# A change to a kernel

A Trainium2 kernel in raw Bass. Each change is traced through the code before it is run; then its result is given, and at the end why.

## The inputs

From the reference program:

~~~python
kernel_name = 'mk_adaln_ffn_d1_seqx_r4_0e0580'
~~~

The reference program's inputs, by name, type and shape:

~~~text
x: float32 [128, 64, 512]
cond_1024: float32 [128, 256]
L0_cond_W3: float32 [256, 512]
L0_cond_b3: float32 [512]
L0_cond_W2: float32 [512, 512]
L0_cond_b2: float32 [512]
L0_ffn_gate_w: float32 [64, 512]
L0_ffn_w_gate: float32 [64, 512, 352]
L0_ffn_w_up: float32 [64, 512, 352]
L0_ffn_w_down: float32 [64, 352, 512]
L0_ffn_sw_gate: float32 [512, 704]
L0_ffn_sw_up: float32 [512, 704]
L0_ffn_sw_down: float32 [704, 512]
~~~

## The kernel

This version passes the check below. Parts that the changes do not touch are left out, as marked.

~~~python
import concourse.bass as bass
from concourse import mybir
from contextlib import ExitStack
F32 = mybir.dt.float32
F32R = mybir.dt.float32r
I32 = mybir.dt.int32
ALU = mybir.AluOpType
ACT = mybir.ActivationFunctionType
AX = mybir.AxisListType.X
P = 128
TOPK = 6
CAP = 64
EXP_UNDERFLOW = -87.3365447
TAKEN = 5.0
SENTINEL = 1.0
def adaln_moe_ffn_kernel(nc, x, cond, W3, b3, W2, b2, gate_w, w_gate, w_up, w_down,
                         sw_gate, sw_up, sw_down, out):
    B, N, D = x.shape
    T = B * N
    Q = cond.shape[1]
    E, _, I = w_gate.shape
    IS = sw_gate.shape[1]
    CH = 512
    NCH = T // CH
    J = CH // P
    KC = D // P
    QC = Q // P
    BPT = P // N
    BPC = CH // N
    NT = IS // P
    TAIL = IS - NT * P
    KT = NT + 1
    GT = 2 * NT + 1
    ROW = D + E
    IT = -(-I // P)
    ITAIL = I - (IT - 1) * P
    NP = E // 2
    NR = CAP // 8
    ND = NCH // 2
    PPC = NP // ND
    assert P == 2 * CAP and N == CAP and TAIL == P // 2 and B == P and E == 64 and NP == PPC * ND and PPC == 4
    xf = x.rearrange("b n d -> (b n) d")
    of = out
    table = nc.dram_tensor("table", [T + CAP, ROW], F32, kind="Internal").ap()
    hT = nc.dram_tensor("hT", [ND, P, KC * CH], F32, kind="Internal").ap()
    def chunk_of(v):
        return 2 * v + 1 if v < ND else 2 * (v - ND)
    ctx = ExitStack()
    with ctx:
        arena_bytes = 207 * 1024 + 512
        ctx.enter_context(nc.sbuf_tensor("arena", [P, arena_bytes // 4], F32))
        base = nc.sbuf_base - arena_bytes
        class Place:
            def __init__(self, at):
                self.at = at
            def __call__(self, name, shape, dt=F32):
                n = 4
                for s in shape[1:]:
                    n *= s
                t = nc.alloc_sbuf_tensor_at(name, shape, dt, offset=self.at)
                self.at += -(-n // 32) * 32
                assert self.at <= base + arena_bytes, (name, self.at - base)
                return t
        def sem(name):
            return ctx.enter_context(nc.semaphore(name))
# ... lines 66 to 77 left out
        outst = keep("outst", [P, 2, D])
# ... lines 79 to 150 left out
        bank = [ctx.enter_context(nc.psum_tensor(f"bank{i}", [P, 512], F32)) for i in range(8)]
        class Sems:
# ... lines 153 to 200 left out
            down_taken = sem("down_taken")
# ... lines 202 to 212 left out
            edown_filled = sem("edown_filled")
            y_ready = sem("y_ready")
            x_kept = sem("x_kept")
            added = sem("added")
        s = Sems
        stage_loaded = [sem(f"stage_loaded{n}") for n in range(3)]
        x_loaded = [sem(f"x_loaded{n}") for n in range(2)]
        scores_stored = [sem(f"scores_stored{n}") for n in range(2)]
        xr_loaded = [sem(f"xr_loaded{n}") for n in range(2)]
        out_stored = [sem(f"out_stored{n}") for n in range(2)]
        gathered = [sem(f"gathered{n}") for n in range(3)]
        gate_in = [[sem(f"gate_in{n}_{e}") for e in range(2)] for n in range(2)]
        up_in = [[sem(f"up_in{n}_{e}") for e in range(2)] for n in range(2)]
        down_in = [sem(f"down_in{e}") for e in range(2)]
        def wait(eng, semaphore, value):
            if value > 0:
                eng.wait_ge(semaphore, value)
# ... lines 230 to 233 left out
        def stage_view(n, k, w):
            return stage[n % 3][:, 0:k * w].rearrange("p (k w) -> p k w", k=k)
        pieces = [([(w2v, stage_view(0, KC, D))], [(w2h[:, :, :], w2l[:, :, :], stage_view(0, KC, D))])]
        for src, at in ((sgv, 0), (suv, 1)):
# ... lines 238 to 253 left out
        SPLITS = splits_before[len(pieces)]
        assert (GT + J) % 3 == 0
        def xm_tile(t, j):
            return t[:, :, j * P:(j + 1) * P]
        def xm_place(n, j):
            return (prod if n % 2 == 1 and j >= 2 else xm)[:, j % 2, :]
        def logits_bank(n):
            return bank[3] if n % 2 == 0 else bank[6]
        def sums_after(p):
            return 2 * (p + 1) + 2 * min((p + 1) // PPC, ND - 1)
        def down_place(v, j):
            return outst2[:, j % 2, :] if v >= ND and j >= 2 else outst[:, j % 2, :]
        MERGE_STEPS = 1 + 2 * NR
        ROUTE_STEPS = 6
        LAST = NCH - 1
        block = ctx.enter_context(nc.Block())
        @block.sync
        def _(sp):
            def load_x(n):
                if n >= 2:
                    sp.wait_ge(s.xt_filled, J * (n - 1))
                sp.dma_start(x32[:, n % 2, :, :],
                             xf[n * CH:(n + 1) * CH, :].rearrange("(j p) d -> p j d", p=P)).then_inc(x_loaded[n % 2], 16)
            def keep_x(n):
                sp.dma_start(of[n * CH:(n + 1) * CH, :].rearrange("(p r) d -> p (r d)", p=P),
                             xf[n * CH:(n + 1) * CH, :].rearrange("(p r) d -> p (r d)", p=P)).then_inc(s.x_kept, 16)
            def store_hT(u):
                sp.wait_ge(s.cond_taken, KC * (2 * u + 1))
                sp.dma_start(hT[u], h32[:, :, :].rearrange("p k t -> p (k t)")).then_inc(s.hT_stored, 16)
            def load_hT(u):
                sp.wait_ge(s.hT_stored, 16 * (u + 1))
                if u == 0:
                    sp.wait_ge(s.rows_filled, KC * NCH)
                sp.wait_ge(s.hh_ready, KC * (NCH + u))
                sp.wait_ge(s.hl_ready, KC * (NCH + u))
                sp.dma_start(h32[:, :, :].rearrange("p k t -> p (k t)"), hT[u]).then_inc(s.h_loaded, 16)
            def store_rows(n):
                sp.wait_ge(s.rows_taken, KC * (n + 1))
                sp.dma_start(table[n * CH:(n + 1) * CH, 0:D].rearrange("(j p) r -> p j r", p=P),
                             hrow[:, :, :]).then_inc(s.rows_stored, 16)
            def store_scores(n):
                sp.wait_ge(s.scores_ready, n + 1)
                sp.dma_start(table[n * CH:(n + 1) * CH, D:ROW].rearrange("(j p) r -> p j r", p=P),
                             sc[:, n % 2, :, :]).then_inc(scores_stored[n % 2], 16)
            def load_xr(v, j):
                wait(sp, out_stored[j % 2], 16 * (2 * v + j // 2))
                if v == 0 and j < 2:
                    sp.wait_ge(s.stage_split_l, SPLITS)
                at = chunk_of(v) * CH + j * P
                sp.dma_start(outst[:, j % 2, :], xf[at:at + P, :]).then_inc(xr_loaded[j % 2], 16)
            def store_out(v, j):
                sp.wait_ge(s.down_taken, J * v + j + 1)
                at = chunk_of(v) * CH + j * P
                sp.dma_start(of[at:at + P, :], outst[:, j % 2, :]).then_inc(out_stored[j % 2], 16)
            gv = w_gate.rearrange("e (p kc) n -> e p (kc n)", kc=KC)
            uv = w_up.rearrange("e (p kc) n -> e p (kc n)", kc=KC)
            def load_gate(p):
                wait(sp, s.egate_filled, p - 1)
                for e in range(2):
                    sp.dma_start(wg[p % 2][e][:, :], gv[p + NP * e]).then_inc(gate_in[p % 2][e], 16)
            def load_up(p):
                wait(sp, s.eup_filled, p - 1)
                for e in range(2):
                    sp.dma_start(wu[p % 2][e][:, :], uv[p + NP * e]).then_inc(up_in[p % 2][e], 16)
            def load_down(p):
                wait(sp, s.edown_filled, p)
                for e in range(2):
                    src = w_down[p + NP * e]
                    sp.dma_start(wd[e][:, 0:IT - 1, :],
                                 src[0:(IT - 1) * P, :].rearrange("(i p) d -> p i d", p=P)).then_inc(down_in[e], 16)
                    sp.dma_start(wd[e][0:ITAIL, IT - 1, :], src[(IT - 1) * P:I, :]).then_inc(down_in[e], 16)
# ... lines 325 to 330 left out
            def load_piece(n):
                if n >= 3:
                    sp.wait_ge(s.stage_split_l, splits_before[n - 2])
                for src, dst in pieces[n][0]:
                    sp.dma_start(dst, src).then_inc(stage_loaded[n % 3], 16)
# ... lines 336 to 341 left out
            sp.dma_start(table[T:T + CAP, :], zrows[:, 0:ROW]).then_inc(s.pads_stored, 16)
            sp.dma_start(of[T:T + CAP, :], zrows[:, 0:D]).then_inc(s.pads_stored, 16)
            load_piece(3)
            load_piece(4)
# ... lines 346 to 378 left out
            load_hT(0)
            sp.wait_ge(s.cond_filled, KC * NCH)
            load_gate(0)
            load_up(0)
            sp.wait_ge(s.logits_filled, NCH)
            load_gate(1)
            load_up(1)
            sp.wait_ge(s.rows_stored, 16 * NCH)
            for n in range(2):
                sp.wait_ge(scores_stored[n], 16 * ND)
            load_down(0)
            v = ND - 1
            store_out(v, 0)
            load_xr(v, 2)
            store_out(v, 1)
            load_xr(v, 3)
            store_out(v, 2)
            store_out(v, 3)
            for p in range(NP):
                if p > 0:
                    load_down(p)
                if p + 2 < NP:
                    load_gate(p + 2)
                    load_up(p + 2)
                if p % PPC == 1 and p // PPC + 1 < ND:
                    load_hT(p // PPC + 1)
            for q in range(2):
                sp.wait_ge(out_stored[q], 32 * ND)
            sp.wait_ge(s.x_kept, 16 * ND)
            sp.wait_ge(s.pads_stored, 32)
            sp.wait_ge(s.added, 16 * (2 * NP + 2 * ND))
        @block.gpsimd
        def _(pool):
            nc.gpsimd.memset(ident[:, :], 0.0).then_inc(s.consts_ident, 1)
            pool.wait_ge(s.consts_ident, 1)
            nc.gpsimd.affine_select(out=ident[:, :], in_=ident[:, :], compare_op=ALU.not_equal, fill=1.0, base=0,
                                    pattern=[[-1, P]], channel_multiplier=1).then_inc(s.consts_ident, 1)
            nc.gpsimd.iota(tokrank[:, :], pattern=[[-P, T // P]], base=T, channel_multiplier=-1,
                           allow_small_or_imprecise_dtypes=True).then_inc(s.slotno_ready, 1)
            nc.gpsimd.iota(slot_no[:, :], pattern=[[0, 2], [1, CAP]], base=0, channel_multiplier=0,
                           allow_small_or_imprecise_dtypes=True).then_inc(s.slotno_ready, 1)
            for n, (_, parts) in enumerate(pieces):
                for k, (h_part, l_part, src) in enumerate(parts):
                    pool.wait_ge(s.stage_split_h, splits_before[n] + k + 1)
                    nc.gpsimd.tensor_tensor(l_part, src, h_part.bitcast(F32),
                                            ALU.subtract).then_inc(s.stage_split_l, 1)
            def gather(p):
                wait(pool, s.y_ready, p - 2)
                nc.gpsimd.indirect_dma_start(
                    out=hg[p % 3][:, :], out_offset=None, in_=table,
                    in_offset=bass.IndirectOffsetOnAxis(ap=idx_pair[:, p:p + 1], axis=0)).then_inc(gathered[p % 3], 16)
            def after_sums(count):
                wait(pool, s.added, 16 * count)
            def scatter(p):
                for e, idx in ((0, idx_pair[0:CAP, p:p + 1]), (1, idx_hi[:, p:p + 1])):
                    pool.wait_ge(s.y_ready, p + 1)
                    after_sums(sums_after(p) - 2 + e)
                    nc.gpsimd.indirect_dma_start(
                        out=of, out_offset=bass.IndirectOffsetOnAxis(ap=idx, axis=0),
                        in_=ysc[p % 3][e * CAP:(e + 1) * CAP, :], in_offset=None,
                        compute_op=ALU.add).then_inc(s.added, 16)
            def add_out(v, half):
                pool.wait_ge(s.down_taken, J * v + 2 * half + 2)
                after_sums(sums_after(PPC * (v - ND) + PPC - 2 if v < 2 * ND - 1 else NP - 1))
                at = chunk_of(v) * CH + 2 * half * P
                nc.gpsimd.dma_start(of[at:at + 2 * P, :].rearrange("(j p) d -> p j d", p=P),
                                    (outst2 if half else outst)[:, :, :],
                                    accum_op=ALU.add).then_inc(s.added, 16)
            pool.wait_ge(s.slots_ready, 1)
            pool.wait_ge(s.rows_stored, 16 * NCH)
            for n in range(2):
                pool.wait_ge(scores_stored[n], 16 * ND)
            pool.wait_ge(s.pads_stored, 32)
            pool.wait_ge(s.xt_filled, J * NCH)
            for p in range(3):
                gather(p)
            for q in range(2):
                pool.wait_ge(out_stored[q], 32 * ND)
            pool.wait_ge(s.x_kept, 16 * ND)
            for p in range(NP):
                pool.wait_ge(s.y_ready, p + 1)
                if p + 3 < NP:
                    gather(p + 3)
                scatter(p)
                if (p % PPC == PPC - 2 and p < NP - 2) or p == NP - 1:
                    for half in range(2):
                        add_out(ND + p // PPC, half)
            pool.wait_ge(s.added, 16 * (2 * NP + 2 * ND))
        @block.scalar
        def _(act):
            def copy(o, i):
                return nc.scalar.activation(o, i, ACT.Copy)
            def split_xm(n, j):
                if j == 0:
                    wait(act, s.cond_filled, KC * n)
                act.wait_ge(s.xm_ready, J * n + j + 1)
                copy(xm_tile(xmh, j), xm_place(n, j).rearrange("p (k t) -> p k t", k=KC)).then_inc(s.xmh_ready, 1)
            def take_cond(n, oc):
# ... lines 477 to 479 left out
                if oc == 0:
                    wait(act, s.lraw_filled, n)
                    wait(act, s.gu_filled, GT * (n // 2))
                    wait(act, s.hT_stored, 16 * ((n + 1) // 2))
                nc.scalar.activation(h32[:, oc, :], bank[5 + oc % 2][:, :], ACT.Relu,
# ... lines 485 to 487 left out
            def take_rows(n, oc):
                if oc == 0:
                    wait(act, s.rows_stored, 16 * n)
                act.wait_ge(s.rows_filled, KC * n + oc + 1)
                copy(hrow[:, :, oc * P:(oc + 1) * P],
                     bank[7][:, :].rearrange("p (j f) -> p j f", j=J)).then_inc(s.rows_taken, 1)
            def take_lraw(n):
                act.wait_ge(s.lraw_filled, n + 1)
                wait(act, s.logits_filled, n)
                copy(lsb[:, :], bank[5][:, :]).then_inc(s.lraw_taken, 1)
            def exp_scores(n):
                act.wait_ge(s.z_ready, n + 1)
                wait(act, s.scores_ready, n)
                nc.scalar.activation(ez[:, :, :], z[:, :, :], ACT.Exp).then_inc(s.exp_ready, 1)
            def silu(v, i):
                t = min(2 * i, GT - 1)
                act.wait_ge(s.gu_filled, GT * v + t + 1)
                wait(act, s.al_ready, KT * v + i - 1)
                m = TAIL if i == NT else P
                nc.scalar.activation(prod[0:m, i % 2, :], bank[t % 3][0:m, :], ACT.Silu).then_inc(s.silu_ready, 1)
            def split_a(v, i):
                if i == 0:
                    wait(act, s.down_filled, J * v)
                    if v == 0:
                        act.wait_ge(s.stage_split_l, SPLITS)
                act.wait_ge(s.prod_ready, KT * v + i + 1)
                m = TAIL if i == NT else P
                copy(ah[0:m, i, :], prod[0:m, i % 2, :]).then_inc(s.ah_ready, 1)
            def split_piece(n):
                act.wait_ge(stage_loaded[n % 3], 16 * loads_before[n])
                for h_part, _, src in pieces[n][1]:
                    copy(h_part, src).then_inc(s.stage_split_h, 1)
# ... lines 520 to 602 left out
            for i in range(ND):
                body(i)
            def split_h(u):
                act.wait_ge(s.h_loaded, 16 * (u + 1))
                act.wait_ge(s.gu_filled, GT * (ND + u))
                for k in range(KC):
                    copy(hh[:, k, :], h32[:, k, :]).then_inc(s.hh_ready, 1)
            def take_rowsT(p):
                if p < NP:
                    act.wait_ge(s.rowsT_filled, p + 1)
                    copy(hgt[:, :, :], bank[5][:, :].rearrange("p (k t) -> p k t", k=KC)).then_inc(s.rowsT_ready, 1)
            def silu_expert(p):
                act.wait_ge(s.egate_filled, p + 1)
                wait(act, s.eact_ready, p)
                nc.scalar.activation(esilu[:, :], bank[3][:, 0:I], ACT.Silu).then_inc(s.esilu_ready, 1)
            def unit(u):
                v, p = ND + u, PPC * u
                silu(v, 0)
                split_a(v, 0)
                if u == 0:
                    take_rowsT(0)
                silu(v, 1)
                silu_expert(p)
                split_a(v, 1)
                silu(v, 2)
                take_rowsT(p + 1)
                split_a(v, 2)
                silu(v, 3)
                silu_expert(p + 1)
                split_a(v, 3)
                silu(v, 4)
                take_rowsT(p + 2)
                split_a(v, 4)
                silu(v, 5)
                split_a(v, 5)
                silu_expert(p + 2)
                take_rowsT(p + 3)
                split_h(u + 1)
                silu_expert(p + 3)
                take_rowsT(p + 4)
            def last_unit():
                v, p = 2 * ND - 1, NP - PPC
                silu(v, 0)
                split_a(v, 0)
                silu_expert(p)
                silu(v, 1)
                take_rowsT(p + 1)
                split_a(v, 1)
                silu(v, 2)
                silu_expert(p + 1)
                split_a(v, 2)
                take_rowsT(p + 2)
                silu(v, 3)
                silu_expert(p + 2)
                split_a(v, 3)
                take_rowsT(p + 3)
                silu(v, 4)
                split_a(v, 4)
                silu_expert(p + 3)
                silu(v, 5)
                split_a(v, 5)
            split_h(0)
            for u in range(ND - 1):
                unit(u)
            last_unit()
        @block.vector
        def _(dve):
            def lower(o, full, high):
                return nc.vector.tensor_tensor(o, full, high.bitcast(F32), ALU.subtract)
            def take_xt(n, j):
                def xt(q):
                    return bank[3 + q][:, :].rearrange("p (k b t) -> p k b t", k=KC, b=BPT)
                def xm4(q):
                    return xm_place(n, j + q).rearrange("p (k b t) -> p k b t", k=KC, b=BPT)
                def of_batches(t, q):
                    at = n * BPC + (j + q) * BPT
                    return t[:, :, at:at + BPT]
                def spread(t):
                    return t.unsqueeze(3).to_broadcast([P, KC, BPT, N])
# ... lines 682 to 690 left out
                for q in range(2):
# ... lines 692 to 694 left out
                    if n % 2 == 0:
                        wait(dve, s.xml_ready, J * (n - (1 if j < 2 else 0)) + q + 1)
                    elif j < 2:
                        dve.wait_ge(s.xml_ready, J * (n - 1) + q + 3)
# ... lines 699 to 706 left out
            def split_xm(n, j):
                dve.wait_ge(s.xmh_ready, J * n + j + 1)
                lower(xm_tile(xml, j), xm_place(n, j).rearrange("p (k t) -> p k t", k=KC),
                      xm_tile(xmh, j)).then_inc(s.xml_ready, 1)
            def split_h(n, oc):
                dve.wait_ge(s.hh_ready, KC * n + oc + 1)
                lower(hl[:, oc, :], h32[:, oc, :], hh[:, oc, :]).then_inc(s.hl_ready, 1)
            def product(v, i):
                t = min(2 * i + 1, GT - 1)
                dve.wait_ge(s.gu_filled, GT * v + t + 1)
                dve.wait_ge(s.silu_ready, KT * v + i + 1)
                m, up0 = (TAIL, TAIL) if i == NT else (P, 0)
                nc.vector.tensor_tensor(prod[0:m, i % 2, :], bank[t % 3][up0:up0 + m, :], prod[0:m, i % 2, :],
                                        ALU.mult).then_inc(s.prod_ready, 1)
            def split_a(v, i):
                dve.wait_ge(s.ah_ready, KT * v + i + 1)
                if i < NT:
                    lower(al[:, i, :], prod[:, i % 2, :], ah[:, i, :]).then_inc(s.al_ready, 1)
                else:
                    lower(ah[TAIL:P, NT, :], prod[0:TAIL, i % 2, :], ah[0:TAIL, NT, :]).then_inc(s.al_ready, 1)
            def take_down(v, j):
                dve.wait_ge(s.down_filled, J * v + j + 1)
                if v < ND:
                    dve.wait_ge(xr_loaded[j % 2], 16 * (2 * v + j // 2 + 1))
                    nc.vector.tensor_tensor(outst[:, j % 2, :], bank[(GT + j) % 3][:, :], outst[:, j % 2, :],
                                            ALU.add).then_inc(s.down_taken, 1)
                else:
                    u = v - ND
                    if u > 0:
                        dve.wait_ge(s.added, 16 * (sums_after(PPC * (u - 1) + PPC - 2) + 2))
                    elif j < 2:
                        dve.wait_ge(out_stored[j % 2], 32 * ND)
                    nc.vector.tensor_copy(down_place(v, j), bank[(GT + j) % 3][:, :]).then_inc(s.down_taken, 1)
            step = [0]
            def link(op):
                step[0] += 1
                op.then_inc(s.route_step, 1)
                dve.wait_ge(s.route_step, step[0])
# ... lines 745 to 765 left out
            def score(n):
                dve.wait_ge(s.exp_ready, n + 1)
                link(nc.vector.reduce_sum(ssum[:, :], ez[:, :, :], AX))
                link(nc.vector.reciprocal(rsum[:, :], ssum[:, :]))
                wait(dve, scores_stored[n % 2], 16 * (n // 2))
                nc.vector.tensor_tensor(sc[:, n % 2, :, :], ez[:, :, :],
                                        rsum[:, :].unsqueeze(2).to_broadcast([P, J, E]),
                                        ALU.mult).then_inc(s.scores_ready, 1)
            def take_ranksT(i):
                dve.wait_ge(s.ranksT_filled, i + 1)
                wait(dve, s.merge_step, MERGE_STEPS * i)
                nc.vector.tensor_copy(cand[:, CAP:CAP + CH], bank[7][:, :]).then_inc(s.merge_step, 1)
            def merge(i, r):
                eight = first[:, 8 * r:8 * r + 8]
# ... lines 780 to 786 left out
            def merges(i, rounds):
                for r in rounds:
                    merge(i, r)
# ... lines 790 to 880 left out
            def combine():
                done = [0]
                def then(op):
                    done[0] += 1
                    op.then_inc(s.final_step, 1)
                    dve.wait_ge(s.final_step, done[0])
                dve.wait_ge(s.merge_step, MERGE_STEPS * ND)
                nc.vector.tensor_copy(both[:, 0:CAP], first[0:E, :])
# ... lines 889 to 894 left out
            def slot_ranks():
                done = [0]
                def then(op):
                    done[0] += 1
                    op.then_inc(s.rank_step, 1)
                    dve.wait_ge(s.rank_step, done[0])
                for half in range(2):
                    op = nc.vector.tensor_copy(firstp[:, half * CAP:(half + 1) * CAP], final[half * NP:(half + 1) * NP, :])
                then(op)
                then(nc.vector.scalar_tensor_tensor(out=slotp[:, :], in0=firstp[:, :], scalar=0.0, in1=slot_no[:, :],
                                                    op0=ALU.is_equal, op1=ALU.mult))
                nc.vector.tensor_tensor(slotp[:, :], slotp[:, :], firstp[:, :], ALU.subtract).then_inc(s.rank_step, 1)
            def slot_rows():
                dve.wait_ge(s.slots_filled, 1)
                nc.vector.tensor_scalar(idx_pair[:, :], bank[5][:, 0:NP], float(T), None, ALU.add)
                nc.vector.tensor_scalar(idx_hi[:, :], bank[5][0:CAP, NP:2 * NP], float(T), None,
                                        ALU.add).then_inc(s.slots_ready, 1)
# ... lines 912 to 937 left out
            for i in range(ND):
                body(i)
            def product_expert(p):
                dve.wait_ge(s.esilu_ready, p + 1)
                dve.wait_ge(s.eup_filled, p + 1)
                wait(dve, s.eactT_filled, p)
                nc.vector.tensor_tensor(eact[:, :], bank[4][:, 0:I], esilu[:, :], ALU.mult).then_inc(s.eact_ready, 1)
            def take_eactT(p):
                dve.wait_ge(s.eactT_filled, p + 1)
                wait(dve, s.edown_filled, p)
                nc.vector.tensor_copy(eactT[:, 0:IT - 1, :],
                                      bank[7][:, 0:(IT - 1) * P].rearrange("p (i t) -> p i t", t=P))
                nc.vector.tensor_copy(eactT[0:ITAIL, IT - 1, :],
                                      bank[7][0:ITAIL, (IT - 1) * P:IT * P]).then_inc(s.eactT_ready, 1)
            def scale_y(p):
                if p < 0:
                    return
                dve.wait_ge(s.edown_filled, p + 1)
                if p >= 3:
                    dve.wait_ge(s.added, 16 * sums_after(p - 3))
                for e in range(2):
                    rows = slice(e * CAP, (e + 1) * CAP)
                    at = D + e * NP + p
                    op = nc.vector.tensor_scalar(ysc[p % 3][rows, :], bank[6][rows, :],
                                                 hg[p % 3][rows, at:at + 1], None, ALU.mult)
                op.then_inc(s.y_ready, 1)
            def unit(u):
                v, p = ND + u, PPC * u
                product(v, 0)
                split_a(v, 0)
                scale_y(p - 1)
                product_expert(p)
                product(v, 1)
                split_a(v, 1)
                take_eactT(p)
                product(v, 2)
                split_a(v, 2)
                scale_y(p)
                product_expert(p + 1)
                product(v, 3)
                split_a(v, 3)
                take_eactT(p + 1)
                product(v, 4)
                product(v, 5)
                split_a(v, 4)
                split_a(v, 5)
                scale_y(p + 1)
                product_expert(p + 2)
                take_down(v, 0)
                take_eactT(p + 2)
                for k in range(KC):
                    split_h(NCH + u + 1, k)
                take_down(v, 1)
                take_down(v, 2)
                scale_y(p + 2)
                product_expert(p + 3)
                take_down(v, 3)
                take_eactT(p + 3)
            def last_unit():
                v, p = 2 * ND - 1, NP - PPC
                product(v, 0)
                split_a(v, 0)
                scale_y(p - 1)
                product_expert(p)
                take_eactT(p)
                product(v, 1)
                split_a(v, 1)
                scale_y(p)
                product_expert(p + 1)
                product(v, 2)
                take_eactT(p + 1)
                split_a(v, 2)
                scale_y(p + 1)
                product_expert(p + 2)
                product(v, 3)
                take_eactT(p + 2)
                split_a(v, 3)
                product(v, 4)
                split_a(v, 4)
                scale_y(p + 2)
                product_expert(p + 3)
                product(v, 5)
                split_a(v, 5)
                take_eactT(p + 3)
                take_down(v, 0)
                scale_y(p + 3)
                for j in range(1, J):
                    take_down(v, j)
            for u in range(ND - 1):
                unit(u)
            last_unit()
        @block.tensor
        def _(pe):
            def three(o, st_h, st_l, mv_h, mv_l, first_mm, last_mm):
                nc.tensor.matmul(o, st_h, mv_h, start=first_mm, stop=False)
                nc.tensor.matmul(o, st_h, mv_l, start=False, stop=False)
                return nc.tensor.matmul(o, st_l, mv_h, start=False, stop=last_mm)
            def transpose_x(n, j):
                if j == 0:
# ... lines 1037 to 1043 left out
            def cond_tile(n, oc):
# ... lines 1045 to 1048 left out
                if oc == 1:
                    wait(pe, s.z_ready, n if n % 2 == 0 else n - 1)
                wait(pe, s.cond_taken, KC * n + oc - 1)
                for k in range(KC):
# ... lines 1053 to 1077 left out
            def logits(n):
# ... lines 1079 to 1086 left out
                op.then_inc(s.logits_filled, 1)
            def gu_tile(v, t):
                if t == 0:
                    h = KC * (2 * v + 2) if v < ND else KC * (NCH + v - ND + 1)
                    pe.wait_ge(s.hh_ready, h)
                    pe.wait_ge(s.hl_ready, h)
                if t < 3:
                    wait(pe, s.down_taken, J * (v - 1) + t + 2 if v > 0 else 0)
                else:
                    u = t - 3
                    if u % 2 == 0:
                        pe.wait_ge(s.silu_ready, KT * v + u // 2 + 1)
                    else:
                        pe.wait_ge(s.prod_ready, KT * v + u // 2 + 1)
                for k in range(KC):
                    op = three(bank[t % 3][:, :], gu[:, t, 0, k, :], gu[:, t, 1, k, :], hh[:, k, :], hl[:, k, :],
                               k == 0, k == KC - 1)
                op.then_inc(s.gu_filled, 1)
            def ranksT(i):
# ... lines 1106 to 1113 left out
                op.then_inc(s.ranksT_filled, 1)
            def down_tile(v, j):
                if j == 0 and v == 0:
                    pe.wait_ge(s.stage_split_l, SPLITS)
                if j == 3:
                    pe.wait_ge(s.down_taken, J * v + 1)
                o = bank[(GT + j) % 3][:, :]
                t = slice(j * P, (j + 1) * P)
                for k in range(NT):
                    if j == 0:
                        pe.wait_ge(s.al_ready, KT * v + k + 1)
                        if k == 0:
                            pe.wait_ge(s.silu_ready, KT * v + NT)
                    three(o, ah[:, k, t], al[:, k, t], sdh[:, k, :], sdl[:, k, :], k == 0, False)
                if j == 0:
                    pe.wait_ge(s.al_ready, KT * (v + 1))
                nc.tensor.matmul(o, ah[:, NT, t], sdh[:, NT, :], start=False, stop=False)
                op = nc.tensor.matmul(o, ah[:, NT, t], sdl[:, NT, :], start=False, stop=True)
                op.then_inc(s.down_filled, 1)
# ... lines 1133 to 1215 left out
            for i in range(ND):
                body(i)
            def rowsT(p):
                if p >= NP:
                    return
                pe.wait_ge(gathered[p % 3], 16 * (p // 3 + 1))
                wait(pe, s.rowsT_ready, p)
                v = hg[p % 3][:, 0:D].rearrange("t (p k) -> t k p", k=KC)
                for k in range(KC):
                    op = nc.tensor.transpose(bank[5][:, k * P:(k + 1) * P], v[:, k, :], ident[:, :])
                op.then_inc(s.rowsT_filled, 1)
            def expert_gate_up(p):
# ... lines 1228 to 1230 left out
                if p == 0:
                    pe.wait_ge(s.z_ready, NCH)
                    pe.wait_ge(s.xm_ready, J * NCH)
                for w, o, came, free, filled in ((wg, bank[3], gate_in, s.esilu_ready, s.egate_filled),
                                                 (wu, bank[4], up_in, s.eact_ready, s.eup_filled)):
# ... lines 1236 to 1244 left out
            def actT(p):
                pe.wait_ge(s.eact_ready, p + 1)
                wait(pe, s.eactT_ready, p)
                for it in range(IT):
                    m = ITAIL if it == IT - 1 else P
                    op = nc.tensor.transpose(bank[7][0:m, it * P:(it + 1) * P], eact[:, it * P:it * P + m], ident[:, :])
                op.then_inc(s.eactT_filled, 1)
            def expert_down(p):
                if p < 0:
                    return
                pe.wait_ge(s.eactT_ready, p + 1)
                wait(pe, s.y_ready, p)
                for e in range(2):
                    pe.wait_ge(down_in[e], 32 * (p + 1))
                for it in range(IT):
                    m = ITAIL if it == IT - 1 else P
                    for e in range(2):
                        half = slice(e * CAP, (e + 1) * CAP)
                        op = nc.tensor.matmul(bank[6][half, :], eactT[0:m, it, half], wd[e][0:m, it, :],
                                              start=(it == 0), stop=(it == IT - 1))
                op.then_inc(s.edown_filled, 1)
            def experts(p):
                expert_down(p - 1)
                expert_gate_up(p)
            def turn(p):
                actT(p)
                rowsT(p + 1)
            def unit(u):
                v, p = ND + u, PPC * u
                gu_tile(v, 0)
                gu_tile(v, 1)
                if u == 0:
                    rowsT(0)
                gu_tile(v, 2)
                experts(p)
                gu_tile(v, 3)
                gu_tile(v, 4)
                turn(p)
                gu_tile(v, 5)
                gu_tile(v, 6)
                experts(p + 1)
                gu_tile(v, 7)
                gu_tile(v, 8)
                turn(p + 1)
                gu_tile(v, 9)
                gu_tile(v, 10)
                experts(p + 2)
                down_tile(v, 0)
                turn(p + 2)
                down_tile(v, 1)
                down_tile(v, 2)
                experts(p + 3)
                down_tile(v, 3)
                turn(p + 3)
            def last_unit():
                v, p = 2 * ND - 1, NP - PPC
                gu_tile(v, 0)
                gu_tile(v, 1)
                experts(p)
                gu_tile(v, 2)
                turn(p)
                gu_tile(v, 3)
                gu_tile(v, 4)
                experts(p + 1)
                gu_tile(v, 5)
                turn(p + 1)
                gu_tile(v, 6)
                experts(p + 2)
                gu_tile(v, 7)
                turn(p + 2)
                gu_tile(v, 8)
                gu_tile(v, 9)
                experts(p + 3)
                gu_tile(v, 10)
                turn(p + 3)
                down_tile(v, 0)
                experts(NP)
                for j in range(1, J):
                    down_tile(v, j)
            v = ND - 1
            down_tile(v, 0)
            down_tile(v, 1)
            down_tile(v, 2)
            pe.wait_ge(s.rank_step, 3)
            nc.tensor.transpose(bank[5][:, 0:NP], slotp[:, :], ident[0:NP, 0:NP])
            nc.tensor.transpose(bank[5][0:CAP, NP:2 * NP], slotp[:, CAP:P],
                                ident[0:NP, 0:NP]).then_inc(s.slots_filled, 1)
            down_tile(v, 3)
            pe.wait_ge(s.slots_ready, 1)
            for u in range(ND - 1):
                unit(u)
            last_unit()
_INS = ['x', 'cond_1024', 'L0_cond_W3', 'L0_cond_b3', 'L0_cond_W2', 'L0_cond_b2', 'L0_ffn_gate_w',
        'L0_ffn_w_gate', 'L0_ffn_w_up', 'L0_ffn_w_down', 'L0_ffn_sw_gate', 'L0_ffn_sw_up', 'L0_ffn_sw_down']
def kernel(**inputs):
    import numpy as _np
    import concourse.bacc as _bacc
    from concourse import mybir as _mybir
    from concourse.bass_utils import run_bass_kernel_spmd as _run
    nc = _bacc.Bacc("TRN2", target_bir_lowering=False, num_devices=1)
    arrays, args = {}, []
    for name in _INS:
        a = _np.ascontiguousarray(inputs[name])
        arrays[f"in_{name}_dram"] = a
        args.append(nc.dram_tensor(f"in_{name}_dram", a.shape, _mybir.dt.from_np(a.dtype), kind="ExternalInput").ap())
    b, n, d = inputs['x'].shape
    args.append(nc.dram_tensor("out_0_dram", (b * n + CAP, d), _mybir.dt.float32, kind="ExternalOutput").ap())
    adaln_moe_ffn_kernel(nc, *args)
    r = _run(nc, [arrays], core_ids=[0])
    return r.results[0]["out_0_dram"][:b * n].reshape(b, n, d)
~~~

## The check

Each version is built for the chip and then run in the instruction-level simulator with its race detector on. The run must end, and the outputs must be finite and agree with the reference within bounds. A version can fail by a data race, a semaphore race, a deadlock, NaN or inf, wrong values, a read of memory that it has not written, or a refusal by the build. The simulator fills memory that was never written with NaN and refuses most reads of bytes that still belong to an earlier tile.

## Change 1, to the kernel above

~~~diff
--- before.py
+++ after.py
@@ -38,6 +38,7 @@
     NR = CAP // 8
     ND = NCH // 2
     PPC = NP // ND
+    GU_SHARE, FIRST_EXPERTS, EXPERTS_APART = 12 / 17, 2.0, 2.7
     assert P == 2 * CAP and N == CAP and TAIL == P // 2 and B == P and E == 64 and NP == PPC * ND and PPC == 4
     xf = x.rearrange("b n d -> (b n) d")
     of = out
@@ -220,6 +221,7 @@
         scores_stored = [sem(f"scores_stored{n}") for n in range(2)]
         xr_loaded = [sem(f"xr_loaded{n}") for n in range(2)]
         out_stored = [sem(f"out_stored{n}") for n in range(2)]
+        last_loaded = [sem(f"last_loaded{n}") for n in range(J)]
         gathered = [sem(f"gathered{n}") for n in range(3)]
         gate_in = [[sem(f"gate_in{n}_{e}") for e in range(2)] for n in range(2)]
         up_in = [[sem(f"up_in{n}_{e}") for e in range(2)] for n in range(2)]
@@ -259,8 +261,30 @@
             return (prod if n % 2 == 1 and j >= 2 else xm)[:, j % 2, :]
         def logits_bank(n):
             return bank[3] if n % 2 == 0 else bank[6]
-        def sums_after(p):
-            return 2 * (p + 1) + 2 * min((p + 1) // PPC, ND - 1)
+        def second_stage():
+            done, p, turned = 0.0, 0, 0
+            for v in range(ND, 2 * ND):
+                for n in range(GT + J):
+                    yield ("gate_up", v, n) if n < GT else ("down", v, n - GT)
+                    done += GU_SHARE if n < GT else 1.0
+                    if v == ND and n == 1:
+                        yield "rows", 0, 0
+                    if p <= NP and done >= FIRST_EXPERTS + p * EXPERTS_APART:
+                        yield "experts", p, 0
+                        p += 1
+                    elif turned < p and turned < NP and done >= FIRST_EXPERTS + (turned + 0.5) * EXPERTS_APART:
+                        yield "turn", turned, 0
+                        turned += 1
+            assert p == NP + 1 and turned == NP
+        sums, after_scatter, after_add = 0, {}, {}
+        for kind, n, j in second_stage():
+            if kind == "experts" and n > 0:
+                sums += 2
+                after_scatter[n - 1] = sums
+            if kind == "down" and n < 2 * ND - 1 and j % 2 == 1:
+                sums += 1
+                after_add[n, j // 2] = sums
+        SUMS = sums
         def down_place(v, j):
             return outst2[:, j % 2, :] if v >= ND and j >= 2 else outst[:, j % 2, :]
         MERGE_STEPS = 1 + 2 * NR
@@ -394,19 +418,27 @@
             load_xr(v, 3)
             store_out(v, 2)
             store_out(v, 3)
-            for p in range(NP):
-                if p > 0:
-                    load_down(p)
-                if p + 2 < NP:
-                    load_gate(p + 2)
-                    load_up(p + 2)
-                if p % PPC == 1 and p // PPC + 1 < ND:
-                    load_hT(p // PPC + 1)
+            for kind, n, j in second_stage():
+                if kind == "gate_up" and j == 1 and n + 1 < 2 * ND:
+                    load_hT(n + 1 - ND)
+                if kind == "experts" and 0 < n < NP:
+                    load_down(n)
+                if kind == "experts" and n + 2 < NP:
+                    load_gate(n + 2)
+                    load_up(n + 2)
+            sp.wait_ge(s.added, 16 * SUMS)
+            at = chunk_of(2 * ND - 1) * CH
+            for j in range(J):
+                rows = of[at + j * P:at + (j + 1) * P, :]
+                sp.dma_start(down_place(2 * ND - 1, j), rows).then_inc(last_loaded[j], 16)
+            for j in range(J):
+                rows = of[at + j * P:at + (j + 1) * P, :]
+                sp.wait_ge(s.down_taken, J * (2 * ND - 1) + j + 1)
+                sp.dma_start(rows, down_place(2 * ND - 1, j)).then_inc(out_stored[j % 2], 16)
             for q in range(2):
-                sp.wait_ge(out_stored[q], 32 * ND)
+                sp.wait_ge(out_stored[q], 32 * (ND + 1))
             sp.wait_ge(s.x_kept, 16 * ND)
             sp.wait_ge(s.pads_stored, 32)
-            sp.wait_ge(s.added, 16 * (2 * NP + 2 * ND))
         @block.gpsimd
         def _(pool):
             nc.gpsimd.memset(ident[:, :], 0.0).then_inc(s.consts_ident, 1)
@@ -427,19 +459,17 @@
                 nc.gpsimd.indirect_dma_start(
                     out=hg[p % 3][:, :], out_offset=None, in_=table,
                     in_offset=bass.IndirectOffsetOnAxis(ap=idx_pair[:, p:p + 1], axis=0)).then_inc(gathered[p % 3], 16)
-            def after_sums(count):
-                wait(pool, s.added, 16 * count)
             def scatter(p):
+                pool.wait_ge(s.y_ready, p + 1)
                 for e, idx in ((0, idx_pair[0:CAP, p:p + 1]), (1, idx_hi[:, p:p + 1])):
-                    pool.wait_ge(s.y_ready, p + 1)
-                    after_sums(sums_after(p) - 2 + e)
+                    wait(pool, s.added, 16 * (after_scatter[p] - 2 + e))
                     nc.gpsimd.indirect_dma_start(
                         out=of, out_offset=bass.IndirectOffsetOnAxis(ap=idx, axis=0),
                         in_=ysc[p % 3][e * CAP:(e + 1) * CAP, :], in_offset=None,
                         compute_op=ALU.add).then_inc(s.added, 16)
             def add_out(v, half):
                 pool.wait_ge(s.down_taken, J * v + 2 * half + 2)
-                after_sums(sums_after(PPC * (v - ND) + PPC - 2 if v < 2 * ND - 1 else NP - 1))
+                pool.wait_ge(s.added, 16 * (after_add[v, half] - 1))
                 at = chunk_of(v) * CH + 2 * half * P
                 nc.gpsimd.dma_start(of[at:at + 2 * P, :].rearrange("(j p) d -> p j d", p=P),
                                     (outst2 if half else outst)[:, :, :],
@@ -455,15 +485,15 @@
             for q in range(2):
                 pool.wait_ge(out_stored[q], 32 * ND)
             pool.wait_ge(s.x_kept, 16 * ND)
-            for p in range(NP):
-                pool.wait_ge(s.y_ready, p + 1)
-                if p + 3 < NP:
-                    gather(p + 3)
-                scatter(p)
-                if (p % PPC == PPC - 2 and p < NP - 2) or p == NP - 1:
-                    for half in range(2):
-                        add_out(ND + p // PPC, half)
-            pool.wait_ge(s.added, 16 * (2 * NP + 2 * ND))
+            for kind, n, j in second_stage():
+                if kind == "experts" and n > 0:
+                    pool.wait_ge(s.y_ready, n)
+                    if n + 2 < NP:
+                        gather(n + 2)
+                    scatter(n - 1)
+                if kind == "down" and (n, j // 2) in after_add and j % 2 == 1:
+                    add_out(n, j // 2)
+            pool.wait_ge(s.added, 16 * SUMS)
         @block.scalar
         def _(act):
             def copy(o, i):
@@ -615,56 +645,21 @@
                 act.wait_ge(s.egate_filled, p + 1)
                 wait(act, s.eact_ready, p)
                 nc.scalar.activation(esilu[:, :], bank[3][:, 0:I], ACT.Silu).then_inc(s.esilu_ready, 1)
-            def unit(u):
-                v, p = ND + u, PPC * u
-                silu(v, 0)
-                split_a(v, 0)
-                if u == 0:
+            split_h(0)
+            for kind, n, j in second_stage():
+                if kind == "gate_up":
+                    if j % 2 == 0:
+                        silu(n, j // 2)
+                    if j % 2 == 1 or j == GT - 1:
+                        split_a(n, j // 2)
+                    if j == GT - 1 and n + 1 < 2 * ND:
+                        split_h(n + 1 - ND)
+                if kind == "rows":
                     take_rowsT(0)
-                silu(v, 1)
-                silu_expert(p)
-                split_a(v, 1)
-                silu(v, 2)
-                take_rowsT(p + 1)
-                split_a(v, 2)
-                silu(v, 3)
-                silu_expert(p + 1)
-                split_a(v, 3)
-                silu(v, 4)
-                take_rowsT(p + 2)
-                split_a(v, 4)
-                silu(v, 5)
-                split_a(v, 5)
-                silu_expert(p + 2)
-                take_rowsT(p + 3)
-                split_h(u + 1)
-                silu_expert(p + 3)
-                take_rowsT(p + 4)
-            def last_unit():
-                v, p = 2 * ND - 1, NP - PPC
-                silu(v, 0)
-                split_a(v, 0)
-                silu_expert(p)
-                silu(v, 1)
-                take_rowsT(p + 1)
-                split_a(v, 1)
-                silu(v, 2)
-                silu_expert(p + 1)
-                split_a(v, 2)
-                take_rowsT(p + 2)
-                silu(v, 3)
-                silu_expert(p + 2)
-                split_a(v, 3)
-                take_rowsT(p + 3)
-                silu(v, 4)
-                split_a(v, 4)
-                silu_expert(p + 3)
-                silu(v, 5)
-                split_a(v, 5)
-            split_h(0)
-            for u in range(ND - 1):
-                unit(u)
-            last_unit()
+                if kind == "experts" and n < NP:
+                    silu_expert(n)
+                if kind == "turn":
+                    take_rowsT(n + 1)
         @block.vector
         def _(dve):
             def lower(o, full, high):
@@ -726,14 +721,16 @@
                     lower(ah[TAIL:P, NT, :], prod[0:TAIL, i % 2, :], ah[0:TAIL, NT, :]).then_inc(s.al_ready, 1)
             def take_down(v, j):
                 dve.wait_ge(s.down_filled, J * v + j + 1)
-                if v < ND:
-                    dve.wait_ge(xr_loaded[j % 2], 16 * (2 * v + j // 2 + 1))
-                    nc.vector.tensor_tensor(outst[:, j % 2, :], bank[(GT + j) % 3][:, :], outst[:, j % 2, :],
+                if v < ND or v == 2 * ND - 1:
+                    if v < ND:
+                        dve.wait_ge(xr_loaded[j % 2], 16 * (2 * v + j // 2 + 1))
+                    else:
+                        dve.wait_ge(last_loaded[j], 16)
+                    nc.vector.tensor_tensor(down_place(v, j), bank[(GT + j) % 3][:, :], down_place(v, j),
                                             ALU.add).then_inc(s.down_taken, 1)
                 else:
-                    u = v - ND
-                    if u > 0:
-                        dve.wait_ge(s.added, 16 * (sums_after(PPC * (u - 1) + PPC - 2) + 2))
+                    if v > ND:
+                        dve.wait_ge(s.added, 16 * after_add[v - 1, j // 2])
                     elif j < 2:
                         dve.wait_ge(out_stored[j % 2], 32 * ND)
                     nc.vector.tensor_copy(down_place(v, j), bank[(GT + j) % 3][:, :]).then_inc(s.down_taken, 1)
@@ -954,78 +951,28 @@
                     return
                 dve.wait_ge(s.edown_filled, p + 1)
                 if p >= 3:
-                    dve.wait_ge(s.added, 16 * sums_after(p - 3))
+                    dve.wait_ge(s.added, 16 * after_scatter[p - 3])
                 for e in range(2):
                     rows = slice(e * CAP, (e + 1) * CAP)
                     at = D + e * NP + p
                     op = nc.vector.tensor_scalar(ysc[p % 3][rows, :], bank[6][rows, :],
                                                  hg[p % 3][rows, at:at + 1], None, ALU.mult)
                 op.then_inc(s.y_ready, 1)
-            def unit(u):
-                v, p = ND + u, PPC * u
-                product(v, 0)
-                split_a(v, 0)
-                scale_y(p - 1)
-                product_expert(p)
-                product(v, 1)
-                split_a(v, 1)
-                take_eactT(p)
-                product(v, 2)
-                split_a(v, 2)
-                scale_y(p)
-                product_expert(p + 1)
-                product(v, 3)
-                split_a(v, 3)
-                take_eactT(p + 1)
-                product(v, 4)
-                product(v, 5)
-                split_a(v, 4)
-                split_a(v, 5)
-                scale_y(p + 1)
-                product_expert(p + 2)
-                take_down(v, 0)
-                take_eactT(p + 2)
-                for k in range(KC):
-                    split_h(NCH + u + 1, k)
-                take_down(v, 1)
-                take_down(v, 2)
-                scale_y(p + 2)
-                product_expert(p + 3)
-                take_down(v, 3)
-                take_eactT(p + 3)
-            def last_unit():
-                v, p = 2 * ND - 1, NP - PPC
-                product(v, 0)
-                split_a(v, 0)
-                scale_y(p - 1)
-                product_expert(p)
-                take_eactT(p)
-                product(v, 1)
-                split_a(v, 1)
-                scale_y(p)
-                product_expert(p + 1)
-                product(v, 2)
-                take_eactT(p + 1)
-                split_a(v, 2)
-                scale_y(p + 1)
-                product_expert(p + 2)
-                product(v, 3)
-                take_eactT(p + 2)
-                split_a(v, 3)
-                product(v, 4)
-                split_a(v, 4)
-                scale_y(p + 2)
-                product_expert(p + 3)
-                product(v, 5)
-                split_a(v, 5)
-                take_eactT(p + 3)
-                take_down(v, 0)
-                scale_y(p + 3)
-                for j in range(1, J):
-                    take_down(v, j)
-            for u in range(ND - 1):
-                unit(u)
-            last_unit()
+            for kind, n, j in second_stage():
+                if kind == "gate_up" and (j % 2 == 1 or j == GT - 1):
+                    product(n, j // 2)
+                    split_a(n, j // 2)
+                    if j == GT - 1 and n + 1 < 2 * ND:
+                        for k in range(KC):
+                            split_h(NCH + n + 1 - ND, k)
+                if kind == "experts":
+                    scale_y(n - 1)
+                    if n < NP:
+                        product_expert(n)
+                if kind == "turn":
+                    take_eactT(n)
+                if kind == "down":
+                    take_down(n, j)
         @block.tensor
         def _(pe):
             def three(o, st_h, st_l, mv_h, mv_l, first_mm, last_mm):
@@ -1269,58 +1216,6 @@
             def turn(p):
                 actT(p)
                 rowsT(p + 1)
-            def unit(u):
-                v, p = ND + u, PPC * u
-                gu_tile(v, 0)
-                gu_tile(v, 1)
-                if u == 0:
-                    rowsT(0)
-                gu_tile(v, 2)
-                experts(p)
-                gu_tile(v, 3)
-                gu_tile(v, 4)
-                turn(p)
-                gu_tile(v, 5)
-                gu_tile(v, 6)
-                experts(p + 1)
-                gu_tile(v, 7)
-                gu_tile(v, 8)
-                turn(p + 1)
-                gu_tile(v, 9)
-                gu_tile(v, 10)
-                experts(p + 2)
-                down_tile(v, 0)
-                turn(p + 2)
-                down_tile(v, 1)
-                down_tile(v, 2)
-                experts(p + 3)
-                down_tile(v, 3)
-                turn(p + 3)
-            def last_unit():
-                v, p = 2 * ND - 1, NP - PPC
-                gu_tile(v, 0)
-                gu_tile(v, 1)
-                experts(p)
-                gu_tile(v, 2)
-                turn(p)
-                gu_tile(v, 3)
-                gu_tile(v, 4)
-                experts(p + 1)
-                gu_tile(v, 5)
-                turn(p + 1)
-                gu_tile(v, 6)
-                experts(p + 2)
-                gu_tile(v, 7)
-                turn(p + 2)
-                gu_tile(v, 8)
-                gu_tile(v, 9)
-                experts(p + 3)
-                gu_tile(v, 10)
-                turn(p + 3)
-                down_tile(v, 0)
-                experts(NP)
-                for j in range(1, J):
-                    down_tile(v, j)
             v = ND - 1
             down_tile(v, 0)
             down_tile(v, 1)
@@ -1331,9 +1226,17 @@
                                 ident[0:NP, 0:NP]).then_inc(s.slots_filled, 1)
             down_tile(v, 3)
             pe.wait_ge(s.slots_ready, 1)
-            for u in range(ND - 1):
-                unit(u)
-            last_unit()
+            for kind, n, j in second_stage():
+                if kind == "gate_up":
+                    gu_tile(n, j)
+                if kind == "down":
+                    down_tile(n, j)
+                if kind == "rows":
+                    rowsT(0)
+                if kind == "experts":
+                    experts(n)
+                if kind == "turn":
+                    turn(n)
 _INS = ['x', 'cond_1024', 'L0_cond_W3', 'L0_cond_b3', 'L0_cond_W2', 'L0_cond_b2', 'L0_ffn_gate_w',
         'L0_ffn_w_gate', 'L0_ffn_w_up', 'L0_ffn_w_down', 'L0_ffn_sw_gate', 'L0_ffn_sw_up', 'L0_ffn_sw_down']
 def kernel(**inputs):
~~~

### Trace

**1. The hunks, in order.**
- Constants `GU_SHARE, FIRST_EXPERTS, EXPERTS_APART`: Python only.
- `last_loaded`: four new semaphores.
- `sums_after` is replaced by the generator `second_stage()` and the tables `after_scatter`, `after_add`, `SUMS`.
- Sync: the loop over `p` becomes a walk over `second_stage()`. The last chunk is now read back from `of` into `outst`/`outst2`, then stored. The final `out_stored` wait rises to `32 * (ND + 1)`.
- Gpsimd: `scatter`, `add_out` and the main loop use the tables; there is no `add_out` for the last chunk.
- Scalar, vector, tensor: `unit`/`last_unit` become walks of the same list. `take_down` for v = 2·ND−1 adds PSUM to the loaded rows. `scale_y` waits on `after_scatter[p - 3]`.

**2. Constants.** B = 128 and N = 64 give T = 8192, NCH = 16, ND = 8, J = 4, NP = 32. The old calls reach tile 10 and silu 5, so NT = 5, GT = 11, KT = 6. KC·P fills a 512-wide bank, so KC = 4.

**3. Generator.** Each v adds 11·12/17 + 4 = 11.765; eight give 94.12. For v = 8, tile 1 gives 1.41 and yields "rows"; tile 2 gives 2.12 and yields experts 0. Turn 0 comes at 3.53 (threshold 3.35) and experts 1 at 4.94 (4.7). Experts 32 needs 88.4. Unit 15 starts at 82.35 and its tiles end at 90.12, so experts 32 falls inside its gate/up tiles, with turn 31 (87.05) before it. Could a step skip a turn, so that experts p+1 precedes turn p? Thresholds are 1.35 apart and a step is at most 1.0, so each gap contains a step and the events alternate. The assert holds. `yield (a) if ... else (b)` yields the whole conditional.

**4. Counts.** Scatters 0..31 give 64 sums, and `add_out` for v = 8..14 gives 14, so SUMS = 78. `after_scatter[0]` = 2: e = 0 waits 0 (skipped), e = 1 waits 16. An `add_out` waits one less than its own count. Can two increments of `added` be in flight? Each accumulate waits for the full count of every earlier one, and Pool issues in the list order from which the tables were built. The chain is strict, which is what the Trainium skill requires of accumulating DMAs on the same bytes.

**5. Pool loop.** At experts n, `y_ready >= n`, then `gather(n + 2)`, then `scatter(n - 1)`. With p = n−1 this is the old pair p+3 and p. n = 1 gathers 3, n = 29 gathers 31, n = 32 scatters 31. `gather(n+2)` overwrites the `hg` slot of n−1, whose `scale_y` is counted by `y_ready` n. Closed.

**6. Gate/up banks and down tiles.** `gu_tile(v, 0..2)` waits down_taken 4(v−1)+2, +3, +4. These are down tiles 1, 2, 3, which sit in banks 0, 1, 2, so the banks match. Tile 3 needs silu 0 (ACT at j = 0); tile 4 needs product 0 (DVE at j = 1); tile 10 needs product 3 (j = 7). All are earlier list places. `down_tile(v,0)` uses bank 2, freed by silu 4. Tiles 1 and 2 are covered by `al_ready` KT·(v+1), and tile 3 waits for `take_down(v,0)`.

**7. ACT against DVE at j = 9 and 10.** ACT runs split_a 4, silu 5, split_a 5, split_h; DVE runs product 4, split_a 4, product 5, split_a 5, four split_h. Is there a cycle? silu 5 waits for `al` of i = 3, product 5 for silu 5, ACT split_a 5 for product 5, DVE split_a 5 for ACT. The chain moves forward only. `silu(v+1, 0)` waits KT·(v+1)−1, which frees `prod` slot 0 (i = 4).

**8. h reload.** `load_hT(1)` now stands at gate_up (8,1), ahead of `load_gate(2)`. It waits hh and hl at KC·17, the same counts that `gu_tile(8,0)` already waits for. So SP is not held by anything later. ACT's `split_h(u)` waits gu_filled 11·(8+u), so `hh` and `hl` have no reader left. The last reload is u = 7 at v = 14. `h32` is refilled only after both splits have read it. The first DVE split of stage two is in left-out lines; the change does not move it.

**9. Expert chain.** `load_down(n)` waits edown_filled n, produced at the same place. `expert_down(n)` runs at experts n+1 and finds count 32(n+1). `load_gate(n+2)` waits egate_filled n+1. `take_eactT(n)` waits for down n−1, already issued at experts n. `product_expert(n)` waits for `actT(n-1)`, which step 3 puts earlier. `rowsT(n+1)` is at turn n, after the gate/up of n on PE, and matmuls complete in program order, so `hgt` is free when `rowsT_filled` arrives. experts(32) goes through partly left-out `expert_gate_up`; the old `last_unit` also called experts(NP).

**10. scale_y and ysc.** `scale_y(n-1)` waits `after_scatter[n - 4]`, made by Pool at experts n−3. Pool between those places only needs earlier `y_ready` counts, earlier down takes and its own earlier sums. The slot of `ysc` is free by then, with no cycle.

**11. outst reuse.** For v = 9..14, `take_down` waits `after_add[v-1, j//2]`: half 0 frees `outst`, half 1 frees `outst2`. For v = 8, j < 2 waits out_stored 256; j ≥ 2 has no wait, and nothing in stage two has used `outst2` before it.

**12. Last chunk.** Does SP's wait for 16·78 depend on a down tile of v = 15? The last accumulates are scatter 31 and `add_out(14, 1)`; neither needs down 15. PE fills banks 2, 0, 1 and stops at tile 3 until take 0; take 0 waits `last_loaded[0]`. No cycle. The loads write `outst`/`outst2` after every add that reads them. They read rows 7168..7679 of `of` after all accumulates; `keep_x` precedes those through Pool's `x_kept` wait. SP's own later `x_kept` wait is therefore not what orders it.

**13. Read back and store.** Each load has its own semaphore, value 16. DVE reads one PSUM and one SBUF operand, both legal. Store j waits down_taken 60+j+1, behind which stands load j, so the reread and rewrite of the same rows are ordered. The value is x + sums + down, the same terms as before.

**14. out_stored.** Stage one gives 16 stores per parity, 256; two more give 288 = 32·9. Could the added increments satisfy an older wait at 256? They follow `added` = 1248, which needs Pool past its own 256 wait, and DVE's takes for v = 8 precede that too. Stores 0 and 2 share a semaphore, but only the total is awaited.

**15. Removed names.** `sums_after` and `after_sums` have no printed use left. Left-out lines cannot be searched; the printed uses were all in second-stage accounting.

**16. Weighing.** No fault follows from the printed lines. The riskiest new access is the SP read of `of` into `outst`; `sp.wait_ge(s.added, 16 * SUMS)` closes it, with `last_loaded[j]` before the DVE add. The forecast is a pass; what remains is a dependence inside left-out lines.

Verdict before the run: it passes the check (chance of passing: 88 in 100).

### Result

The version passed the check. It also gave the right result on a Trainium2 chip.

## Why change 1 passed

A near version failed with a semaphore race:

~~~text
SemaphoreRace: DVE (I-5565) waits for semaphore $171 xr_loaded0 >= 272, which can be met by SP (I-779) (incremented it to 272) and also by SP (I-781) (incremented it to 288): on hardware the wait may pass after either.
~~~

From that version to this one:

~~~diff
--- before.py
+++ after.py
@@ -39,5 +39,5 @@
     ND = NCH // 2
     PPC = NP // ND
-    GU_SHARE, FIRST_EXPERTS, EXPERTS_APART = 12 / 17, 2.0, 2.6
+    GU_SHARE, FIRST_EXPERTS, EXPERTS_APART = 12 / 17, 2.0, 2.7
     assert P == 2 * CAP and N == CAP and TAIL == P // 2 and B == P and E == 64 and NP == PPC * ND and PPC == 4
     xf = x.rearrange("b n d -> (b n) d")
@@ -222,4 +222,5 @@
         xr_loaded = [sem(f"xr_loaded{n}") for n in range(2)]
         out_stored = [sem(f"out_stored{n}") for n in range(2)]
+        last_loaded = [sem(f"last_loaded{n}") for n in range(J)]
         gathered = [sem(f"gathered{n}") for n in range(3)]
         gate_in = [[sem(f"gate_in{n}_{e}") for e in range(2)] for n in range(2)]
@@ -430,5 +431,5 @@
             for j in range(J):
                 rows = of[at + j * P:at + (j + 1) * P, :]
-                sp.dma_start(down_place(2 * ND - 1, j), rows).then_inc(xr_loaded[j % 2], 16)
+                sp.dma_start(down_place(2 * ND - 1, j), rows).then_inc(last_loaded[j], 16)
             for j in range(J):
                 rows = of[at + j * P:at + (j + 1) * P, :]
@@ -722,5 +723,8 @@
                 dve.wait_ge(s.down_filled, J * v + j + 1)
                 if v < ND or v == 2 * ND - 1:
-                    dve.wait_ge(xr_loaded[j % 2], 16 * (2 * min(v, ND) + j // 2 + 1))
+                    if v < ND:
+                        dve.wait_ge(xr_loaded[j % 2], 16 * (2 * v + j // 2 + 1))
+                    else:
+                        dve.wait_ge(last_loaded[j], 16)
                     nc.vector.tensor_tensor(down_place(v, j), bank[(GT + j) % 3][:, :], down_place(v, j),
                                             ALU.add).then_inc(s.down_taken, 1)
~~~

The easiest place to break is the last chunk's read-back. SP issues four loads with no wait between them, and DVE consumes them one at a time. Each load has its own semaphore, `then_inc(last_loaded[j], 16)`, and DVE waits `dve.wait_ge(last_loaded[j], 16)`. Only one DMA can supply that full 16.

The near version put loads j = 0 and j = 2 both on `xr_loaded0`. Stage one had left it at 16·16 = 256. DVE waited for 16·(2·8 + 0 + 1) = 272, while the two loads raised it to 272 and 288. The message names the increments, I-779 and I-781; that these are j = 0 and j = 2 is likely from issue order. The Trainium skill's DMA page gives the rule: with two DMAs in flight on one semaphore, early completions of the later one can fill the earlier one's count.

Stage one shares `xr_loaded` safely. `load_xr(v, 2)` waits for `out_stored` of `store_out(v, 0)`, and that store waits `down_taken`, so DVE's wait for j = 0 has already passed.

The loads themselves follow `sp.wait_ge(s.added, 16 * SUMS)`, with SUMS = 64 + 14 = 78, so the reread rows are complete.

The trace in hindsight. Step 13 decided it: "Each load has its own semaphore, value 16" is what removes the near version's race, though the step did not spell out the race that sharing would bring. The other difference, `EXPERTS_APART` from 2.6 to 2.7, only moves the places of the expert steps in the list and does not touch the shared semaphore. Step 14 rightly passed the shared `out_stored`, because only the total of 288 is awaited after the last stores.

The recounts hold: 78 sums, rows 7168 to 7679, experts 32 due at 88.4, and the wait at 1248. Step 8 (first DVE split), step 9 (`expert_gate_up`) and step 15 (other uses of the removed names) rested partly on left-out lines. The simulator pass settles those doubts for the checker, and the right result on the chip supports it there.

To carry over. When a change issues several DMA loads back to back and a consumer waits for them one by one, check that no two loads in flight share a semaphore on which an intermediate count is awaited.
